# A change to a kernel

A Trainium2 kernel in raw Bass. Each change is traced through the code before it is run; then its result is given, and at the end why.

## The inputs

From the reference program:

~~~python
kernel_name = 'mk_macaron_d1_jaxref_r8_01b902'
~~~

The reference program's inputs, by name, type and shape:

~~~text
L0_attn_x: float32 [1, 1024, 256]
L0_attn_ln1_g: float32 [256]
L0_attn_ln1_b: float32 [256]
L0_attn_ln2_g: float32 [256]
L0_attn_ln2_b: float32 [256]
L0_attn_tm_g: float32 [256]
L0_attn_tm_b: float32 [256]
L0_attn_time_decay: float32 [256]
L0_attn_time_first: float32 [256]
L0_attn_Wk: float32 [256, 256]
L0_attn_Wv: float32 [256, 256]
L0_attn_Wr: float32 [256, 256]
L0_attn_Wo: float32 [256, 256]
L0_attn_bo: float32 [256]
L0_attn_cm_g: float32 [256]
L0_attn_cm_b: float32 [256]
L0_attn_Wck: float32 [256, 1024]
L0_attn_Wcv: float32 [1024, 256]
L0_attn_Wcr: float32 [256, 256]
L0_ffn_norm1_w: float32 [256]
L0_ffn_norm2_w: float32 [256]
L0_ffn_wq: float32 [256, 2048]
L0_ffn_wk: float32 [256, 512]
L0_ffn_wv: float32 [256, 512]
L0_ffn_wo: float32 [2048, 256]
L0_ffn_gate_w: float32 [256, 8]
L0_ffn_w1: float32 [8, 256, 512]
L0_ffn_w3: float32 [8, 256, 512]
L0_ffn_w2: float32 [8, 512, 256]
~~~

## The kernel

This version passes the check below. Parts that the changes do not touch are left out, as marked.

~~~python
from contextlib import ExitStack
import numpy as np
import concourse.bass as bass
from concourse import mybir
F32 = mybir.dt.float32
F32R = mybir.dt.float32r
BF16 = mybir.dt.bfloat16
F16 = mybir.dt.float16
I32 = mybir.dt.int32
U32 = mybir.dt.uint32
ALU = mybir.AluOpType
ACT = mybir.ActivationFunctionType
# ... lines 13 to 15 left out
NT, DC = T // P, D // P
HEADS, KVH, HD = 16, 4, 128
REP = HEADS // KVH
# ... lines 19 to 24 left out
HALF = 512
# ... lines 26 to 46 left out
def group_order(more, opening=False, carry=False):
    steps = {}
    def add(engine, step, us, place, *before):
        steps[step] = (engine, us, place + DUE.get(step[0], 0.0), [x for x in before if x in steps])
    blocks = [("kk", 1, DUE["q1"] - DUE["q1_each"])] if opening else []
    blocks += [("q1", k, DUE["q1"] + DUE["q1_each"] * k) for k in range(REP)]
    if more:
        blocks += [("q0", k, DUE["q0"] + DUE["q0_each"] * k) for k in range(REP)] + [("k", 0, 6.9), ("k", 1, 7.1)]
# ... lines 55 to 67 left out
    for i in range(NT + (EARLY if more else 0)):
        for hd in range(REP if i >= EARLY else 0):
            w = (i % NT + 1) * P
            add("PE", ("scores", i, hd), scores_us(w), i - 0.8 + 0.2 * hd, ("scores", i, hd - 1), ("scores", i - 1, REP - 1),
                ("turn", i - 2, i - 2), ("exp", i - 2, hd))
            add("DVE", ("max", i, hd), 0.08 + w / 990, i - 0.8 + 0.2 * hd, ("scores", i, hd), ("max", i, hd - 1),
                ("max", i - 1, REP - 1), ("attn_low", i - 4, 0))
            add("ACT", ("exp", i, hd), 0.24 + w / 1200, i - 0.8 + 0.2 * hd, ("max", i, hd), ("exp", i, hd - 1),
                ("exp", i - 1, REP - 1))
        if i >= NT:
            continue
        for j in range(i + 1):
# ... lines 80 to 82 left out
            bank, ring = m_of.get(m - 2, (-1, -1)), m_of.get(m - 3, (-1, -1))
            last = m_of.get(m - 1, (-1, -1))
            add("PE", ("turn", i, j), 0.44, at, ("exp", i, REP - 1), ("low", *bank), ("values", *ring), ("turn", *last))
# ... lines 86 to 90 left out
        if not more and i == NT - 1:
            for t in range(NT):
                at = NT - 1 + (t + 1) / NT
                add("PE", ("hT", t, 0), 0.22, at, ("added", t, 1), ("exp", NT - 1, REP - 1), ("hT", t - 1, 0), ("hT_out", t - 3, 0))
                add("ACT", ("hT_out", t, 0), 0.33, at, ("hT", t, 0), ("hT_out", t - 1, 0))
                add("PE", ("gate", t, 0), 0.25, at, ("hT_out", t, 0), ("gate", t - 1, 0))
    for n, (w, k, at) in enumerate(blocks):
        before = [(what, *blocks[n - 1][:2]) for what in ("project", "crossed", "straight", "rotated")] if n else [None] * 4
        two = [(what, *blocks[n - 2][:2]) for what in ("rotated",)] if n > 1 else [None]
        free = {"kk": None, "q1": None, "q0": ("scores", 3, REP - 1), "k": ("scores", NT - 1, REP - 1)}[w]
        add("PE", ("project", w, k), 1.39, at, before[0], free, ("w_split", 0, 0) if w in ("q0", "k") else None)
        add("ACT", ("crossed", w, k), 1.22, at, ("project", w, k), before[1], two[0])
        add("DVE", ("straight", w, k), 0.6, at, ("crossed", w, k), before[2])
        add("Pool", ("rotated", w, k), 5.34, at, ("crossed", w, k), ("straight", w, k), before[3])
        if (w, k) == ("q1", REP - 1) and more:
            add("Pool", ("w_split", 0, 0), 5.4, at + 0.1, ("project", w, k), ("rotated", w, k))
    if opening:
        for t in range(4, NT):
# ... lines 109 to 111 left out
            add("ACT", ("v_high", t, 0), 0.6, place, ("v", t, 0), ("v_high", t - 1, 0))
            add("DVE", ("v_low", t, 0), 0.69, place, ("v_high", t, 0), ("v_low", t - 1, 0))
            for i in range(t, NT):
                later.append((("values", i, t), ("v_low", t, 0)))
        later += [(("values", 1, 0), ("v_low", 6, 0)), (("scores", 4, 0), ("v_low", 5, 0))]
    for step in steps:
        if step[0] == "scores" and step[1] == 4:
            later.append((step, ("rotated", "q1", step[2])))
        if step[:2] == ("scores", NT):
            later += [(step, ("rotated", "q0", hd)) for hd in range(REP)] + [(step, ("rotated", "k", 0))]
    for step, before in later:
        steps[step][3].append(before)
    leaves = {"scores": ["exp"], "project": ["straight"], "v": ["v_low"]}
    free_at = dict.fromkeys(("PE", "ACT", "DVE", "Pool"), 0.0)
    done, orders, slots = {}, {e: [] for e in free_at}, []
    while len(done) < len(steps):
        best = None
        for step, (engine, us, at, before) in steps.items():
            if step in done or any(x not in done for x in before):
                continue
            start = max([free_at[engine]] + [done[x] + (HOP if steps[x][0] != engine else 0.07 * (engine != "PE")) for x in before])
            if step[0] in leaves and len(slots) >= 2:
                user = slots[-2]
                left = [(what, *user[1:]) for what in leaves[user[0]]]
                if any(x not in done for x in left):
                    continue
                start = max([start] + [done[x] + HOP for x in left])
            rank = (max(start, free_at[engine] + SLACK[engine]), at, start)
            if best is None or rank < best[0]:
                best = (rank, start, step)
        _, start, step = best
        engine, us, _, _ = steps[step]
        done[step] = free_at[engine] = start + us
        orders[engine].append(step)
        if step[0] in leaves:
            slots.append(step)
    return orders, max(done.values())
EARLY = 2
def scores_at(i):
    w = (i + 1) * P
    if w <= HALF:
        return 0, [(0, w)]
    if w - HALF > P:
        return 0, [(0, HALF), (HALF, w)]
    return HALF - w // 2, [(0, w // 2), (w // 2, w)]
DUE = {"q1": 0.52, "q1_each": 0.55, "q0": 12.79, "q0_each": -0.87, "scores": -0.1, "max": 3.51, "exp": -10.28,
       "turn": 0.18, "high": -18.47, "low": 9.71, "values": 14.03, "attn_high": 10.81, "attn_low": 8.77, "out": 2.86,
       "added": -8.89, "project": 0.44, "crossed": 3.72, "straight": -8.98, "rotated": -8.26}
SLACK = {"PE": 0.08, "ACT": 0.49, "DVE": 0, "Pool": 0.19}
def slot_users(order):
    found, n, last = {}, 0, [None, None]
    for step in order["PE"]:
        if step[0] in ("scores", "project") or step == ("v", NT - 1, 0):
            found[step] = (n % 2, last[n % 2])
            last[n % 2] = step
            n += 1
    return found, last
_first = [("k", 0)] + [("q0", k) for k in range(REP)]
V_BANK = [4, 5, 7, 6, 1, 3, 7]
# ... lines 171 to 201 stand in the diff
C_TOKEN = C_SLOT + NS * E
C_CHOICE = C_TOKEN + NT
C_SPARE = C_CHOICE + TOPK * NT
C_PLACE = C_SPARE + NS
C_LEFT = C_PLACE + P
C_TILE = C_LEFT + NT
C_ALL = C_TILE + 24
CHOICES = TOPK * NT
def constants():
    inv = (1.0 / THETA ** (np.arange(0, HD, 2, dtype=np.float32) / np.float32(HD))).astype(np.float32)
    ang = np.arange(T, dtype=np.float32)[None, :] * inv[:, None]
    cos, sin = np.cos(ang).astype(np.float32), np.sin(ang).astype(np.float32)
    rope = np.concatenate([np.concatenate([cos, cos]), np.concatenate([-sin, sin])], axis=1)
    ident = np.eye(P, dtype=np.float32)
    r = np.arange(P)
    mask = np.where(r[None, :] <= r[:, None], 0.0, -BIG).astype(np.float32)
    before = (r[:, None] < r[None, :]).astype(np.float32) / P
    small = np.zeros((P, C_ALL), np.float32)
    e = np.arange(E)
    small[:, C_KEY:C_KEY + E] = E - e
    small[:, C_THR:C_THR + E * E] = np.tile(np.where(e == 0, -1, e), E)
    small[:, C_BEFORE:C_BEFORE + E * E] = (e[None, :] < e[:, None]).ravel()
    small[:, C_SLOT:C_TOKEN] = np.repeat(np.arange(NS), E)
    small[:, C_TOKEN:C_CHOICE] = r[:, None] + P * np.arange(NT)
    small[:, C_CHOICE:C_SPARE] = 1 + r[:, None] + P * np.arange(CHOICES)
    small[:, C_SPARE:C_PLACE] = T + r[:, None]
    small[:, C_PLACE:C_LEFT] = -r[None, :] / P
    small[:, C_TILE:C_TILE + NS] = ROUND + np.arange(NS)
    small[:, C_LEFT:C_TILE] = T - 1 - r[:, None] - P * np.arange(NT)
    return {
        "c_rope": np.ascontiguousarray(rope, np.float32),
        "c_square": np.ascontiguousarray(np.concatenate([ident, mask, before], axis=1)),
        "c_small": small,
    }
def macaron(nc, a, out, scratch):
    rows_dram, sum_dram = scratch
    sums = [sum_dram, out.rearrange("a t d -> (a t) d")]
    with ExitStack() as ctx:
        def sb(name, shape, dt=F32, c=ctx):
            return c.enter_context(nc.sbuf_tensor(name, shape, dt))
        def sem(name):
            return ctx.enter_context(nc.semaphore(name))
        ps = ctx.enter_context(nc.psum_tensor("ps", [P, 8, 512], F32))
        h = sb("h", [P, NT, D])
        rope = sb("rope", [P, 2, T])
        with ExitStack() as phase:
            sb("x_place", [P, NT, D], c=phase)
            xs = sb("xs", [P, 2, D], c=phase)
            ys = sb("ys", [P, 2, D], c=phase)
            xsT = sb("xsT", [P, 2, 2, DC, P], F32R, c=phase)
            hid = sb("hid", [P, 2, F], c=phase)
            hidT = sb("hidT", [P, 2, F], c=phase)
        with ExitStack() as phase:
            sb("x_place_too", [P, 2 * NT, D], c=phase)
            cr_high = sb("cr_high", [P, DC, D], F32R, c=phase)
            u = sb("u", [P, D], c=phase)
            vmix = sb("vmix", [P, DC], c=phase)
            keep = sb("keep", [P, DC], c=phase)
            moment = sb("moment", [P, 4, NT, 2], c=phase)
# ... lines 261 to 272 left out
        square = sb("square", [P, 3, P])
        ident = square[:, 0, :]
        square16 = sb("square16", [P, 3, P], BF16)
        ones16 = sb("ones16", [P, P], BF16)
        ones16x4 = ones16[:].rearrange("p (o n) -> p o n", o=1).broadcast_to([P, 4, P])
# ... lines 278 to 294 left out
        with ExitStack() as phase:
# ... lines 296 to 299 left out
            straight = sb("straight", [P, 2, HALF], c=phase)
            crossed = sb("crossed", [P, 2, HALF], c=phase)
# ... lines 302 to 313 left out
        wv_in = straight
# ... lines 315 to 325 left out
            both = sb("both", [P, NT, E], BF16, c=phase)
# ... lines 327 to 355 left out
        with ExitStack() as phase:
# ... lines 357 to 367 left out
            kT_high = sb("kT_high", [P, IC, HALF], F32R, c=phase)
            kT_low = sb("kT_low", [P, IC, HALF], F32R, c=phase)
# ... lines 370 to 379 left out
        crossed4 = [crossed[:, 0, :], crossed[:, 1, :], probs[:, 0, 2, EARLY * P:EARLY * P + HALF],
                    probs[:, 0, 0, EARLY * P:EARLY * P + HALF]]
        straight4 = probs[:, 1, :, EARLY * P:EARLY * P + HALF]
        N1, N2, TMG, TMB, CMG, CMB, TF, TD = range(8)
        OUTER, FIRST_NORM, INNER, LAST_NORM = range(4)
        S = {}
        for name in (
            "square_in consts_in x_in x_read bd_ready onehot_ready ys_low x_sum x_ready stored scales_ready y_dve first_key rope_late x_in_last cols_in n1_in rope_in saved_late qkv_in wo_in saved base_in spare_in halved halves_in added ids_ready "
            "h_ready owner_ready dve_step consts_ready var_ready std_ready y_ready turned xT_ready "
            "w_split wo_split projected_qk v_done_ps wv_in wv_high wv_low cross_ready straight_ready rotated qk_ready v_high v_low "
            "sines_in qk_sum qk_high "
# ... lines 391 to 416 left out
        def softmax_n(gg, i, hd):
            if gg % KVH == 0 and i < EARLY:
                return gg * SOFT + (hd * EARLY + i if hd < REP else EARLY * REP)
# ... lines 420 to 422 left out
        class Group:
            def __init__(self, f, g, order):
# ... lines 425 to 427 left out
                self.qk0 = 10 * KVH * f + (0 if first else len(_first) + 10 * g + (1 if g else 0))
                self.qk = {}
                for step in order["PE"]:
                    if step[0] == "project":
                        self.qk[step[1:]] = len(self.qk)
            def slot(self, step):
                return self.users[step][0]
            def v_bank(self, t):
                return V_BANK[t] if t < len(V_BANK) else 2 * self.slot(("v", t, 0))
            def terms(self, block):
# ... lines 438 to 440 left out
                r = self.qk0 - len(_first) * (self.gg // KVH + 1) + n
                return straight[:, r % 2, :], crossed[:, r % 2, :]
# ... lines 443 to 446 left out
        def qk_place(what, k):
            if what in ("k", "kk"):
                return REP * HD, k, keysT[:, :, k * HALF:(k + 1) * HALF]
            half = int(what[1])
            return k * HD, half, queriesT[:, :, k, half * HALF:(half + 1) * HALF]
        block = ctx.enter_context(nc.Block())
        @block.sync
        def _(sp):
# ... lines 455 to 466 left out
            def attention_weights(f):
                def load(g, first=False):
# ... lines 469 to 471 left out
                    if first:
                        sp.dma_start(square[:], a["c_square"].rearrange("p (k n) -> p k n", k=3)).then_inc(S["square_in"], 16)
# ... lines 474 to 477 left out
                        sp.dma_start(rope[:, :, 0:HALF], rope_dram[:, :, 0:HALF]).then_inc(S["rope_in"], 16)
                    if g == 0:
                        sp.dma_start(wv_in[:], wv_d).then_inc(S["wv_in"], 16)
                    if first:
                        sp.dma_start(rope[:, :, HALF:], rope_dram[:, :, HALF:]).then_inc(S["rope_late"], 16)
# ... lines 483 to 553 left out
        def _(pool):
# ... lines 555 to 560 left out
            def group(f, g, order):
                grp = Group(f, g, order)
                for what, i, k in order["Pool"]:
# ... lines 564 to 569 left out
                    _, half, dst = qk_place(i, k)
                    n, (direct, across) = grp.qk_n((i, k)), grp.terms((i, k))
                    pool.wait_ge(S["cross_ready"], n + 1)
                    r = n - len(_first) * (f + 1)
                    pool.tensor_tensor(across, across, rope[:, 1, half * HALF:(half + 1) * HALF], ALU.mult
# ... lines 575 to 611 left out
            def attention(f):
# ... lines 613 to 617 left out
                pool.wait_ge(S["qk_ready"], 10 * KVH * f + len(_first))
                pool.wait_ge(S["h_ready"], NT * (f + 1))
                pool.wait_ge(S["consts_ready"], 1)
# ... lines 621 to 658 left out
        def _(act):
# ... lines 660 to 664 left out
            def group(f, g, order):
                grp = Group(f, g, order)
                gg = grp.gg
                for what, i, k in order["ACT"]:
                    if what == "crossed":
                        n, (_, across), s = grp.qk_n((i, k)), grp.terms((i, k)), grp.slot(("project", i, k))
                        scale = SCALE if i in ("k", "kk") else 1.0
                        act.wait_ge(S["projected_qk"], n + 1)
                        if order is FIRST and grp.qk[i, k] >= 4:
                            act.wait_ge(S["qk_sum"], len(_first) * f + grp.qk[i, k] - 3)
# ... lines 675 to 683 left out
                    if what == "qk_high":
                        (direct, _), (_, _, dst) = grp.terms((i, k)), qk_place(i, k)
                        act.wait_ge(S["qk_sum"], len(_first) * f + grp.qk[i, k] + 1)
                        act.activation(dst[:, 0], direct, ACT.Copy).then_inc(S["qk_high"], 1)
                    if what == "late_sqrt":
                        stream_sqrt(1)
                        act.activation(half[:, 1:2], half[:, 0:1], ACT.Exp)
                    if what == "late_y":
                        take_y(f, i)
                    if what == "late_high":
                        token_high(f, 1, i)
                    if what == "v_high":
                        act.wait_ge(S["v_done_ps"], NT * f + i + 1)
                        act.activation(values[:, 0, i, :], ps[:, grp.v_bank(i), :], ACT.Copy).then_inc(S["v_high"], 1)
                    if what == "exp":
                        n, w, slot_n = softmax_n(gg, i, k), (i % NT + 1) * P, grp.slot(("scores", i, k))
                        m, r = (i % 2) * REP + k, (i % 4) * REP + k
                        at, _ = scores_at(i % NT)
# ... lines 702 to 737 left out
            def token_high(f, half, c):
                act.wait_ge(S["n1_in"], 16)
                act.wait_ge(S["turned"], NT * f + 4 * half + 4)
                act.activation(tokT[:, 0, c, half * HALF:(half + 1) * HALF], ps[:, 2 * c + half, :], ACT.Copy,
# ... lines 742 to 877 left out
            def take(half):
                act.wait_ge(S["z_turned"], 1 + half)
                for c in range(DC):
                    act.activation(xT[:, c, 1 + half * HALF:1 + (half + 1) * HALF], ps[:, 4 + 2 * half + c, :], ACT.Identity,
                                   scale=cols[:, c, TMG:TMG + 1], bias=cols[:, c, TMB:TMB + 1]).then_inc(S["xT_taken"], 1)
            def mix_shifted(half):
                place = slice(half * HALF, (half + 1) * HALF)
# ... lines 885 to 890 left out
            def high(half):
                for c in range(DC):
                    place = slice(1 + half * HALF, 1 + (half + 1) * HALF)
# ... lines 894 to 971 left out
        def _(dve):
            steps = [0]
            def link(ins):
                steps[0] += 1
                ins.then_inc(S["dve_step"], 1)
                dve.wait_ge(S["dve_step"], steps[0])
            n_std = [0]
            late = [0]
            def stream_norms(half):
                n_std[0] += 1
                cols4 = slice(4 * half, 4 * half + 4)
                for t in range(4 * half, 4 * half + 4):
                    last = dve.bn_aggr(meanvar[:, t, :], stats[:, t, :])
                link(last)
                link(dve.tensor_scalar(var[:, 0, cols4], meanvar[:, cols4, 1], EPS, None, ALU.add))
                link(dve.reciprocal(std[:, 0, cols4], var[:, 0, cols4]))
                link(dve.tensor_tensor(var[:, 1, cols4], meanvar[:, cols4, 1], std[:, 0, cols4], ALU.mult))
                dve.tensor_scalar(var[:, 1, cols4], var[:, 1, cols4], EPS, None, ALU.add).then_inc(S["var_ready"], 1)
                return n_std[0]
            def scales(half, n):
                cols4 = slice(4 * half, 4 * half + 4)
                dve.wait_ge(S["std_ready"], n)
                link(dve.reciprocal(rstd[:, :, cols4], std[:, :, cols4]))
                link(dve.tensor_tensor(std[:, 0, cols4], rstd[:, 0, cols4], rstd[:, 1, cols4], ALU.mult))
                dve.scalar_tensor_tensor(out=std[:, 1, cols4], in0=meanvar[:, cols4, 0], scalar=-1.0, in1=std[:, 0, cols4],
                                         op0=ALU.mult, op1=ALU.mult).then_inc(S["scales_ready"], 1)
            def take_h(t):
                dve.tensor_scalar(h[:, t, :], x[:, t, :], meanvar[:, t, 0:1], rstd[:, 0, t:t + 1],
                                  ALU.subtract, ALU.mult).then_inc(S["h_ready"], 1)
            def token_low(f, half, c):
                place = slice(half * HALF, (half + 1) * HALF)
                dve.wait_ge(S["n1_in"], 16)
                dve.wait_ge(S["tokT_high"], 4 * f + 2 * half + c + 1)
                dve.scalar_tensor_tensor(
                    out=tokT[:, 1, c, place], in0=ps[:, 2 * c + half, :], scalar=cols[:, c, N1:N1 + 1],
                    in1=tokT[:, 0, c, place].bitcast(F32), op0=ALU.mult, op1=ALU.subtract).then_inc(S["xT_ready"], 2)
            def value_weights(f):
                dve.wait_ge(S["wv_high"], f + 1)
                dve.tensor_tensor(w_v[:, 1], wv_in[:], w_v[:, 0].bitcast(F32), ALU.subtract).then_inc(S["wv_low"], 1)
            dve.memset(ones[:], 1.0)
            dve.memset(causal[:, 0:T - P], 0.0)
            dve.memset(half[:], 0.5)
            link(dve.memset(ones16[:], 1.0 / P))
            def attention(f):
                if f == 0:
                    dve.wait_ge(S["x_in"], 16)
                    for t in range(NT // 2):
                        last = dve.bn_stats(stats[:, t, :], x[:, t, :])
                    link(last)
                    scales(0, stream_norms(0))
                    for t in range(Y_DVE):
                        dve.tensor_scalar(y[:, t, :], x[:, t, :], meanvar[:, t, 0:1], std[:, 0, t:t + 1],
                                          ALU.subtract, ALU.mult).then_inc(S["y_dve"], 1)
                    dve.wait_ge(S["first_key"], 1)
                    dve.tensor_tensor(w_qkv[:, 1, :, REP * HD:], w_in[:, :, REP * HD:], w_qkv[:, 0, :, REP * HD:].bitcast(F32),
                                      ALU.subtract).then_inc(S["first_key"], 1)
                    for t in range(NT // 2):
                        take_h(t)
                    for c in range(DC):
                        token_low(f, 0, c)
                    dve.wait_ge(S["x_in_last"], 16)
                    for t in range(NT // 2, NT):
# ... lines 1034 to 1046 stand in the diff
                    dve.wait_ge(S["consts_in"], 16 * 2)
                    dve.wait_ge(S["cols_in"], 16 * 7)
                    dve.tensor_copy(token_ids[:], small[:, C_TOKEN:C_CHOICE]).then_inc(S["ids_ready"], 1)
                    for c in range(DC):
                        dve.tensor_scalar(gate[:, c, :], gate[:, c, :], cols[:, c, N2:N2 + 1], None, ALU.mult
                                          ).then_inc(S["gate_ready"], 1)
                for g in range(1, KVH - 1):
                    group(f, g, ORDERS[True])
                group(f, KVH - 1, ORDERS[False])
                dve.wait_ge(S["out_added"], REP * NT * KVH * (f + 1))
            def group(f, g, order):
                grp = Group(f, g, order)
                gg = grp.gg
                for what, i, k in order["DVE"]:
                    if what == "straight":
                        n, (direct, _), s = grp.qk_n((i, k)), grp.terms((i, k)), grp.slot(("project", i, k))
                        _, half, _ = qk_place(i, k)
                        dve.wait_ge(S["cross_ready"], n + 1)
                        if order is FIRST and grp.qk[i, k] >= 4:
                            dve.wait_ge(S["qk_ready"], n - 3)
                        dve.scalar_tensor_tensor(out=direct, in0=ps[:, 2 * s, :],
                                                 scalar=SCALE if i in ("k", "kk") else 1.0,
                                                 in1=rope[:, 0, half * HALF:(half + 1) * HALF],
                                                 op0=ALU.mult, op1=ALU.mult).then_inc(S["straight_ready"], 1)
                    if what == "times_sines":
                        n, (_, across) = grp.qk_n((i, k)), grp.terms((i, k))
                        dve.tensor_tensor(across, across, rope[:, 1, 0:HALF], ALU.mult).then_inc(S["sines_in"], 1)
                    if what == "qk_sum":
                        n, (direct, across) = grp.qk_n((i, k)), grp.terms((i, k))
                        dve.wait_ge(S["sines_in"], len(_first) * f + grp.qk[i, k] + 1)
                        dve.wait_ge(S["straight_ready"], n + 1)
                        dve.tensor_tensor(direct, direct, across, ALU.add).then_inc(S["qk_sum"], 1)
                    if what == "qk_low":
                        n, (direct, _), (_, _, dst) = grp.qk_n((i, k)), grp.terms((i, k)), qk_place(i, k)
# ... lines 1081 to 1086 stand in the diff
                        take_h(i)
                    if what == "late_low":
                        token_low(f, 1, i)
                    if what == "v_low":
                        dve.wait_ge(S["v_high"], NT * f + i + 1)
                        dve.tensor_tensor(values[:, 1, i, :], ps[:, grp.v_bank(i), :], values[:, 0, i, :].bitcast(F32), ALU.subtract
                                          ).then_inc(S["v_low"], 1)
                    if what == "max":
                        s, w, m = 2 * grp.slot(("scores", i, k)), (i % NT + 1) * P, (i % 2) * REP + k
                        dve.wait_ge(S["scores_ready"], softmax_n(gg, i, k) + 1)
                        at, _ = scores_at(i % NT)
                        row = ps[:, s:s + 2, :].rearrange("p b n -> p (b n)")[:, at:at + w]
                        dve.tensor_tensor_reduce(out=row, in0=row, in1=causal[:, T - w:T], scale=-1.0, scalar=LARGEST,
                                                 op0=ALU.add, op1=ALU.min, accum_out=negmax[:, m:m + 1]
                                                 ).then_inc(S["max_ready"], 1)
                    if what == "low":
                        m = turns_before(i) + k
                        dve.wait_ge(S["probsT_high"], TURNS * gg + m + 1)
                        dve.tensor_tensor(probsT[:, m % 3, 1, :], ps[:, 4 + m % 2, :], probsT[:, m % 3, 0, :].bitcast(F32),
                                          ALU.subtract).then_inc(S["probsT_low"], 1)
                    if what == "attn_low":
                        m = (i % 4) * REP
                        dve.wait_ge(S["attnT_high"], NT * gg + i + 1)
                        dve.tensor_tensor(attnT[:, i % 2, 1, :], ps[:, 6 + i % 2, :], attnT[:, i % 2, 0, :].bitcast(F32),
                                          ALU.subtract).then_inc(S["attnT_low"], 1)
                        dve.reciprocal(rowinv[:, m:m + REP], rowsum[:, m:m + REP]).then_inc(S["rowinv_ready"], 1)
                    if what == "added":
                        m = (i % 4) * REP
                        dve.wait_ge(S["rowinv_ready"], NT * gg + i + 1)
                        dve.wait_ge(S["out_ps"], 2 * (NT * gg + i) + k + 1)
                        for hd in (2 * k, 2 * k + 1):
                            if hd:
                                dve.wait_ge(S["out_added"], REP * (NT * gg + i) + hd)
                            dve.scalar_tensor_tensor(out=h[:, i % NT, :], in0=ps[:, out_bank(i, k, order), (hd % 2) * D:(hd % 2 + 1) * D],
                                                     scalar=rowinv[:, m + hd:m + hd + 1], in1=h[:, i % NT, :],
                                                     op0=ALU.mult, op1=ALU.add).then_inc(S["out_added"], 1)
                        if k == 1 and order is ORDERS[False] and i >= 0:
                            dve.wait_ge(S["out_added"], REP * (NT * gg + i + 1))
                            dve.scalar_tensor_tensor(out=w_in[:, 0, 0:D], in0=h[:, i, :], scalar=1.0 / D, in1=h[:, i, :],
                                                     op0=ALU.mult, op1=ALU.mult, accum_out=var[:, 1, i:i + 1]
                                                     ).then_inc(S["squared"], 1)
            def route(f):
                bc = lambda ap: ap.rearrange("p (t o) -> p t o", o=1).broadcast_to([P, NT, E])
                keys = small[:, C_KEY:C_KEY + E].rearrange("p (o e) -> p o e", o=1).broadcast_to([P, NT, E])
                dve.wait_ge(S["logits_ps"], f + 1)
                logits = ps[:, 3, 0:NT * E].rearrange("p (t e) -> p t e", t=NT)
                for k in range(TOPK):
                    src = logits if k == 0 else work[:]
                    if k == 1:
                        n_std[0] += 1
                        dve.wait_ge(S["std_ready"], n_std[0])
                        dve.reciprocal(rstd[:, 0:1, :], std[:, 0:1, :]).then_inc(S["rstd_ready"], 1)
                        link(dve.scalar_tensor_tensor(out=work[:], in0=pick[:, 0], scalar=-BIG, in1=logits,
                                                      op0=ALU.mult, op1=ALU.add))
                    link(dve.tensor_reduce(top[:, k, :], src, AX.X, ALU.max))
                    link(dve.tensor_tensor(pick[:, k], src, bc(top[:, k, :]), ALU.is_equal))
                    link(dve.tensor_tensor(pick[:, k], pick[:, k], keys, ALU.mult))
                    link(dve.tensor_reduce(key[:], pick[:, k], AX.X, ALU.max))
                    link(dve.tensor_tensor(pick[:, k], pick[:, k], bc(key[:]), ALU.is_equal))
                dve.tensor_tensor(both[:], pick[:, 0], pick[:, 1], ALU.add).then_inc(S["pick_ready"], 1)
# ... lines 1147 to 1316 left out
            def mix(half):
                place, next_place = slice(half * HALF, (half + 1) * HALF), slice(1 + half * HALF, 1 + (half + 1) * HALF)
# ... lines 1319 to 1346 left out
            def low(half):
                place = slice(1 + half * HALF, 1 + (half + 1) * HALF)
# ... lines 1349 to 1374 left out
            def rwkv():
# ... lines 1376 to 1399 left out
                def gated(n, step):
                    dve.wait_ge(S["dve_step"], step)
# ... lines 1402 to 1430 left out
                for c in range(DC):
                    last = dve.tensor_tensor(Wvg[:, c, :], ps[:, c, 0:D], Wvg[:, c, :], ALU.mult)
                last.then_inc(S["z_sum"], 1)
                value_weight_low(1)
                edge_low()
                dve.wait_ge(S["vs_ps"], 1)
                dve.tensor_copy(vmix[:], ps[:, 2, 0:DC]).then_inc(S["vmix_ready"], 1)
                mix(1)
                dve.wait_ge(S["u_done"], 1)
                link(dve.tensor_tensor(u[:], ps[:, 3, 0:D], rows[:, 4, :], ALU.add))
                wide = u[:].rearrange("p (o d) -> p o d", o=1).broadcast_to([P, 2, D])
                g0 = gate(0)
                g1 = gate(1)
                gated(0, g0)
                gated(1, g1)
                dve.wait_ge(S["r_used"], 2)
                moments(INNER, h, range(0, 4))
                c0 = spread(INNER, 0)
                step = centred(INNER, h, 2, range(0, 4))
                g2 = gate(2)
                invert(INNER, 0, c0)
                dve.wait_ge(S["dve_step"], step)
                d0 = affine(INNER, 0, 3, 0)
                g3 = gate(3)
                invert(LAST_NORM, 0, d0)
                shift(LAST_NORM, 0)
                gated(2, g2)
                gated(3, g3)
                dve.wait_ge(S["r_used"], 4)
                moments(INNER, h, range(4, NT))
                c1 = spread(INNER, 1)
                low(0)
                step = centred(INNER, h, 2, range(4, NT))
                squares(0)
                invert(INNER, 1, c1)
                dve.wait_ge(S["dve_step"], step)
                d1 = affine(INNER, 0, 3, 1)
                add_h(0)
                add_h(1)
                invert(LAST_NORM, 1, d1)
                shift(LAST_NORM, 1)
                gated_value(0)
                gated_value(1)
                low(1)
                gated_value(2)
                add_h(2)
                add_h(3)
                link(gated_value(3))
                squares(1)
                first_half = stream_norms(0)
                dve.wait_ge(S["w_split"], 2 * KVH + 1)
                dve.tensor_tensor(w_qkv[:, 1], w_in[:], w_qkv[:, 0].bitcast(F32), ALU.subtract).then_inc(S["w_split"], 1)
                scales(0, first_half)
                gated_value(4)
                for t in range(NT // 2):
                    take_h(t)
                gated_value(5)
                for c in range(DC):
                    token_low(1, 0, c)
# ... lines 1490 to 1496 stand in the diff
            attention(1)
            moe(1)
        @block.tensor
        def _(pe):
            def spin(n, bank=4):
                for _ in range(n):
                    pe.matmul(ps[:, bank, :], ones16[:], ones16x4, start=True, stop=True)
            def turn_tokens(f, t):
                if f == 0 and t < Y_DVE:
                    pe.wait_ge(S["y_dve"], t + 1)
                else:
                    pe.wait_ge(S["y_ready"], NT * f + t + 1 - Y_DVE)
                for c in range(DC):
                    last = pe.transpose(ps[:, 2 * c + t // 4, (t % 4) * P:(t % 4 + 1) * P], y[:, t, c * P:(c + 1) * P], ident)
                last.then_inc(S["turned"], 1)
            def attention(f):
                if f == 0:
                    pe.wait_ge(S["dve_step"], 1)
                    spin(OPENING_SPINS[0])
                    pe.wait_ge(S["square_in"], 16)
                    for t in range(NT // 2):
                        turn_tokens(f, t)
                    spin(OPENING_SPINS[1])
                pe.wait_ge(S["xT_ready"], NT * f + 4)
                group(f, 0, FIRST)
                group(f, 0, SECOND)
                for g in range(1, KVH - 1):
                    group(f, g, ORDERS[True])
                group(f, KVH - 1, ORDERS[False])
            def products(dst, lhsT, rhs, start, stop):
                pe.matmul(dst, lhsT[0], rhs[0], start=start, stop=False)
                pe.matmul(dst, lhsT[1], rhs[0], start=False, stop=False)
                return pe.matmul(dst, lhsT[0], rhs[1], start=False, stop=stop)
            def parts(tensor, *index):
                index += (slice(None),) * (len(tensor.shape) - 2 - len(index))
                return [tensor[(slice(None), part) + index] for part in range(2)]
            def group(f, g, order):
                grp = Group(f, g, order)
                gg = grp.gg
                every = slice(None)
                for step in order["PE"]:
                    what, i, k = step
                    if step in grp.users:
                        (s, user), of = grp.users[step], grp
                        if user is None and order is not FIRST:
                            of = Group(f, 0, FIRST) if g == 0 else Group(f, g - 1, SECOND if g == 1 else ORDERS[True])
                            user = of.last[s]
                        if user is not None and user[0] == "scores":
                            pe.wait_ge(S["exp_done"], softmax_n(of.gg, user[1], user[2]) + 1)
                        elif user is not None and user[0] == "v":
# ... lines 1547 to 1552 stand in the diff
                        if i == 0:
                            pe.wait_ge(S["wv_low"], f + 1)
                            if f:
                                pe.wait_ge(S["cv_used"], NT)
                        if i == 4:
                            pe.wait_ge(S["xT_ready"], NT * (f + 1))
                        if i == 6:
                            pe.wait_ge(S["v_low"], NT * f + 3)
                        for c in range(DC):
                            last = products(ps[:, grp.v_bank(i), :], parts(tokT, c, slice(i * P, (i + 1) * P)), parts(w_v, c),
                                            c == 0, c == DC - 1)
                        last.then_inc(S["v_done_ps"], 1)
                    if what == "project":
                        if order is FIRST and i == "k" and f == 0:
                            pe.wait_ge(S["first_key"], 2)
                        else:
                            pe.wait_ge(S["w_split"], 2 * (gg + (1 if i in ("q1", "kk") or order is FIRST else 2)))
                        col, half, _ = qk_place(i, k)
                        for c in range(DC):
                            last = products(ps[:, 2 * s, :], parts(w_qkv, c, slice(col, col + HD)),
                                            parts(tokT, c, slice(half * HALF, (half + 1) * HALF)), c == 0, c == DC - 1)
                        last.then_inc(S["projected_qk"], 1)
                    if what == "scores":
                        if order is FIRST and i == 0:
                            pe.wait_ge(S["qk_ready"], 10 * gg + k + 2)
                        elif i % NT == 0 and k == 0 and order is not FIRST:
                            pe.wait_ge(S["qk_ready"], 10 * (gg + i // NT) + 5)
                        if i == 4:
                            pe.wait_ge(S["qk_ready"], 10 * gg + 6 + k + 1)
                            if g == 0:
                                pe.wait_ge(S["v_low"], NT * f + 6)
                        i %= NT
                        w = (i + 1) * P
                        q = parts(queriesT, k, slice(i * P, (i + 1) * P))
                        at, cuts = scores_at(i)
                        pair = ps[:, 2 * s:2 * s + 2, :].rearrange("p b n -> p (b n)")
                        for n, (lo, hi) in enumerate(cuts):
                            last = products(pair[:, at + lo:at + hi], q, parts(keysT, slice(lo, hi)), True, True)
                        last.then_inc(S["scores_ready"], 1)
                    if what == "turn":
                        m = turns_before(i) + k
                        if m < 2 and g == 0:
                            pe.wait_ge(S["v_low"], NT * f + m + 1)
                        if k == 0:
                            pe.wait_ge(S["exp_done"], softmax_n(gg, i, REP))
                        if m >= 2:
                            pe.wait_ge(S["probsT_low"], TURNS * gg + m - 1)
                        for hd in range(REP):
                            last = pe.transpose(ps[:, 4 + m % 2, hd * P:(hd + 1) * P],
                                                probs[:, i % 2, hd, k * P:(k + 1) * P], ident)
                        last.then_inc(S["turn_done"], 1)
                    if what == "values":
                        m = turns_before(i) + k
                        pe.wait_ge(S["probsT_low"], TURNS * gg + m + 1)
                        if g == 0 and k == i:
                            pe.wait_ge(S["v_low"], NT * f + (4, 7, 7, 7, 7, 7, 7, 8)[i])
                        if k == 0 and (g or i >= 2):
                            pe.wait_ge(S["out_added"], REP * (NT * gg + i - 1))
                        last = products(ps[:, 6 + i % 2, :], parts(values, k, slice(g * HD, (g + 1) * HD)), [probsT[:, m % 3, 0], probsT[:, m % 3, 1]],
                                        k == 0, k == i)
# ... lines 1613 to 1694 left out
            def moe(f):
                spin(SPINS[0])
                pe.wait_ge(S["pick_ready"], f + 1)
                pe.matmul(ps[:, 1, 0:NT * E], square16[:, 2, :], both[:].rearrange("p t e -> p (t e)"), start=True, stop=False)
                for s in range(1, NT):
                    pe.matmul(ps[:, 1, s * E:NT * E], ones16[:], both[:, 0:NT - s, :].rearrange("p t e -> p (t e)"),
                              start=False, stop=(s == NT - 1))
                for t in range(NT):
                    last = pe.matmul(ps[:, 1, 128:128 + E], ones16[:], both[:, t, :], start=(t == 0), stop=(t == NT - 1))
                last.then_inc(S["routing_ps"], 1)
                spin(SPINS[1])
# ... lines 1706 to 1710 left out
                spin(SPINS[2])
# ... lines 1712 to 1748 left out
            def turn_normed(n, t, bank):
                pe.wait_ge(S["z_ready"], n + 1)
                for c in range(DC):
                    last = pe.transpose(ps[:, bank + c, (t % 4) * P:(t % 4 + 1) * P], y[:, t, c * P:(c + 1) * P], ident)
# ... lines 1753 to 1775 left out
            def squares_in(th):
                for ic in range(IC):
# ... lines 1778 to 1782 left out
                    for c in range(DC):
                        place, key_of = slice(th * HALF, (th + 1) * HALF), slice(ic * P, (ic + 1) * P)
# ... lines 1785 to 1809 left out
            def rwkv():
# ... lines 1811 to 1814 left out
                spin(SPINS[3], 6)
# ... lines 1816 to 1836 left out
                spin(SPINS[4], 0)
# ... lines 1838 to 1840 left out
                spin(SPINS[5], 0)
# ... lines 1842 to 1883 left out
~~~

## The check

Each version is built for the chip and then run in the instruction-level simulator with its race detector on. The run must end, and the outputs must be finite and agree with the reference within bounds. A version can fail by a data race, a semaphore race, a deadlock, NaN or inf, wrong values, a read of memory that it has not written, or a refusal by the build. The simulator fills memory that was never written with NaN and refuses most reads of bytes that still belong to an earlier tile.

## Change 1, to the kernel above

~~~diff
--- before.py
+++ after.py
@@ -171,31 +171,33 @@
 def opening():
     pe, act, dve, pool = [], [], [], []
     blocks, early = len(_first), len(_first) + REP
+    late = range(NT // 2, NT)
+    def rotate(n):
+        return [(step, *_first[n]) for step in ("straight", "times_sines", "qk_sum")]
+    def lows(*which):
+        return [("qk_low", *_first[n]) for n in which]
     for n in range(blocks):
-        pe += [("project", *_first[n])]
-        pe += [("v", n - 1, 0)] if n in (1, 2) else []
-    pe += [("late_turn", t, 0) for t in range(NT // 2, NT)]
-    pe += [("v", 2, 0)]
-    for k in range(REP):
+        pe += [("project", *_first[n])] + ([("v", n - 1, 0)] if n in (1, 2) else [])
+    pe += [("spin", 6, 5), ("scores", 0, 0)] + [("late_turn", t, 0) for t in late] + [("v", 2, 0), ("scores", 1, 0)]
+    for k in range(1, REP):
+        pe += [("spin", 6, 4)] if k < REP - 1 else [("v", 3, 0)]
         pe += [("scores", i, k) for i in range(EARLY)]
-        pe += [("v", 3 + k, 0)] if k < REP - 1 else []
-    for n in range(early):
-        act += [("crossed", *_first[n])] if n < blocks else []
-        act += [("late_sqrt", 0, 0)] if n == 0 else []
-        act += [("qk_high", *_first[n - 1])] if 0 <= n - 1 < blocks else []
-        act += [("late_y", t, 0) for t in (2 * n, 2 * n + 1)] if n in (2, 3) else []
-        act += [("late_high", c, 0) for c in range(DC)] if n == 4 else []
-        act += [("exp", i, n - 4) for i in range(EARLY) if 0 <= n - 4 < REP]
-        act += [("v_high", n - 5, 0)] if 0 <= n - 5 < 4 else []
-        dve += [("straight", *_first[n]), ("times_sines", *_first[n])] if n < blocks else []
-        dve += [("late_scales", 0, 0)] if n == 0 else []
-        dve += [("qk_sum", *_first[n])] if n < blocks else []
-        dve += [("qk_low", *_first[n - 1])] if 0 <= n - 1 < blocks else []
-        dve += [("late_low", c, 0) for c in range(DC)] if n == 4 else []
-        dve += [("late_h", NT // 2, 0)] if n == 4 else []
-        dve += [("max", i, n - 4) for i in range(EARLY) if 0 <= n - 4 < REP]
-        dve += [("v_low", n - 5, 0)] if 0 <= n - 5 < 4 else []
-        dve += [("late_h", t, 0) for t in range(NT // 2 + 1, NT)] if n == early - 2 else []
+    pe += [("v", 4, 0), ("v", 5, 0)]
+    for n in range(blocks):
+        act += [("crossed", *_first[n])]
+        act += [("qk_high", *_first[n - 1])] if 0 < n < blocks - 1 else []
+        act += [("late_sqrt", 0, 0)] if n == 2 else []
+        act += [("late_y", t, 0) for t in late] if n == 3 else []
+    act += [("qk_high", *_first[3]), ("exp", 0, 0), ("qk_high", *_first[4]), ("exp", 1, 0), ("v_high", 0, 0)]
+    act += [("exp", 0, 1), ("late_high", 0, 0), ("exp", 1, 1), ("v_high", 1, 0), ("late_high", 1, 0)]
+    act += [("exp", i, k) for k in range(2, REP) for i in range(EARLY)] + [("v_high", 2, 0), ("v_high", 3, 0)]
+    dve += rotate(0) + rotate(1) + lows(0) + [("late_norms", 0, 0)]
+    dve += rotate(2) + lows(1) + [("late_scales", 0, 0)]
+    dve += rotate(3) + lows(2) + [("late_h", NT // 2, 0), ("max", 0, 0)]
+    dve += rotate(4) + [("max", 1, 0)] + lows(3) + [("max", 0, 1), ("max", 1, 1)] + lows(4)
+    dve += [("v_low", 0, 0), ("max", 0, 2), ("late_low", 0, 0), ("max", 1, 2), ("v_low", 1, 0)]
+    dve += [("max", 0, 3), ("late_low", 1, 0), ("max", 1, 3), ("v_low", 2, 0), ("v_low", 3, 0)]
+    dve += [("late_h", t, 0) for t in late[1:]]
     return {"PE": pe, "ACT": act, "DVE": dve, "Pool": pool}
 FIRST = opening()
 C_KEY, C_THR, C_BEFORE, C_SLOT = 0, 8, 72, 136
@@ -1034,13 +1036,12 @@
                         last = dve.bn_stats(stats[:, t, :], x[:, t, :])
                     link(last)
                     value_weights(f)
-                    late[0] = stream_norms(1)
                     dve.wait_ge(S["square_in"], 16)
-                    dve.tensor_copy(square16[:], square[:]).then_inc(S["consts_ready"], 1)
                     link(dve.tensor_copy(causal[:, T - P:T], square[:, 1, :]))
                     dve.wait_ge(S["rope_in"], 16)
                 group(f, 0, FIRST)
                 if f == 0:
+                    dve.tensor_copy(square16[:], square[:]).then_inc(S["consts_ready"], 1)
                     dve.wait_ge(S["rope_late"], 16)
                 group(f, 0, SECOND)
                 if f == 0:
@@ -1081,6 +1082,8 @@
                         dve.wait_ge(S["qk_high"], len(_first) * f + grp.qk[i, k] + 1)
                         dve.tensor_tensor(dst[:, 1], direct, dst[:, 0].bitcast(F32), ALU.subtract
                                           ).then_inc(S["qk_ready"], 1)
+                    if what == "late_norms":
+                        late[0] = stream_norms(1)
                     if what == "late_scales":
                         scales(1, late[0])
                     if what == "late_h":
@@ -1490,7 +1493,6 @@
                 value_weights(1)
                 gated_value(6)
                 link(gated_value(7))
-                late[0] = stream_norms(1)
             attention(0)
             moe(0)
             rwkv()
@@ -1547,6 +1549,8 @@
                             pe.wait_ge(S["v_low"], NT * f + user[1] + 1)
                         elif user is not None:
                             pe.wait_ge(S["straight_ready"], of.qk_n(user[1:]) + 1)
+                    if what == "spin":
+                        spin(k, i)
                     if what == "late_turn":
                         turn_tokens(f, i)
                     if what == "v":
~~~

### Trace

1. Hunks.
- `opening()`: new PE, ACT and DVE orders for `FIRST`. It adds `spin` steps on bank 6, moves `scores` ahead of `late_turn` and moves `late_high`/`late_low` later. It touches PSUM banks 0-7 and the semaphores `qk_ready`, `turned`, `exp_done`, `v_low`.
- DVE `attention`: `stream_norms(1)` is removed. The `square16` copy (`consts_ready`) moves after `group(f, 0, FIRST)`.
- DVE `group`: new step `late_norms` (`var_ready`, `n_std`).
- `rwkv`: `stream_norms(1)` is removed.
- PE `group`: new step `spin(k, i)`.

2. Orders, taking NT = 8 (`V_BANK` has 7 entries and the values wait table has 8), DC = 2, with `_first` = k0, q0, q1, q2, q3.
- PE: proj k, proj q0, v0, proj q1, v1, proj q2, proj q3, spin, scores(0,0), turns 4-7, v2, scores(1,0), spin, scores(0,1), (1,1), spin, (0,2), (1,2), v3, (0,3), (1,3), v4, v5.
- `slot_users` alternates slots: k→0, q0→1, q1→0, q2→1, q3→0, scores(0,0)→1, (1,0)→0, (0,1)→1, (1,1)→0, and so on.
- Slot 0 is banks 0-1 and slot 1 is banks 2-3.
- `scores_at(0)` gives `0, [(0, 128)]` and `scores_at(1)` gives `0, [(0, 256)]`. So scores(0,k) lands in bank 2 and scores(1,k) in bank 0.

3. Banks of the late turns. `turn_tokens` writes `ps[:, 2 * c + t // 4, ...]`; for t = 4..7 that is banks 1 and 3. `token_high(f, 1, c)` and `token_low(f, 1, c)` read `2 * c + half`, also banks 1 and 3. Does an early score overwrite them before they are read? By step 2 the early scores touch only banks 0 and 2, and projections write `2 * s`, also 0 and 2. The two sets are disjoint.

4. Cycles on PE's waits.
- scores(0,0) waits `qk_ready` ≥ 2 and `straight_ready` for q2. On DVE, `lows(0)`, `lows(1)` and `rotate(3)` all precede max(0,0).
- proj q3 waits on straight q1, which DVE issues in `rotate(2)`.
- straight q3 has `grp.qk` = 4 and waits `qk_ready` ≥ n − 3 = 1, already met by `lows(0)`.
- ACT crossed q3 waits `qk_sum` ≥ 1, from `rotate(0)`.
- The late turns wait on `y_ready` from `late_y`. That step follows `late_sqrt` on ACT and needs `late_scales`.
- The chain on that path: DVE late_norms (`var_ready`), ACT crossed q1, qk_high q0, late_sqrt, then DVE `rotate(2)`, `lows(1)`, late_scales. `lows(1)` needs qk_high q0, which sits before late_sqrt, so no cycle forms.
- ACT late_y sits before crossed q3, and late_scales precedes `rotate(4)`, so that also resolves.

5. Middle trips.
- scores(1,0) has user proj q3 and waits straight q3 in `rotate(4)`. That comes after max(0,0), which needs only scores(0,0).
- ACT exp(0,0) needs max(0,0), and qk_high q3 needs `rotate(4)`; both arrive.
- scores(0,1) waits `qk_ready` ≥ 3 (`lows(2)`) and exp(0,0).
- scores(0,2) waits ≥ 4: `lows(3)` comes after max(1,0).
- scores(0,3) waits ≥ 5: `lows(4)` comes after max(1,1).
- `softmax_n` gives hd·2 + i, and the scores, max and exp orders all run (0,0), (1,0), (0,1), ..., (1,3). The counts match.
- The late_low steps need late_high 0 (after exp(0,1)) and late_high 1 (after exp(1,1)). v4 waits `xT_ready` ≥ 8, reached at late_low 1, which follows max(0,3) and is independent of v4.
- No deadlock appears.

6. Query reads. scores(1,k) has no `qk_ready` wait of its own, but scores(0,k) precedes it on PE with that wait, so its reads of `queriesT` are covered.

7. Does the spin on bank 6 disturb a value tile?
- `spin(k, i)` with (6, 5) runs 5 matmuls into bank 6. `V_BANK` puts v0→4, v1→5, v2→7, v3→6, v4→1, v5→3.
- All three spins precede v3, and v3 opens with `start=True`. The Trainium skill, page "PSUM — Partial Sum Buffer", states that matmuls start and complete in program order, so v3's result stands.
- v_high 3 waits `v_done_ps` ≥ 4.
- `ones16` was written before `pe.wait_ge(S["dve_step"], 1)`, which is met at the linked memset.

8. Bank 6 at f = 1. The printed `take(half)` reads banks 4 + 2·half + c, so banks 6 and 7 for half 1. The spin comes after `pe.wait_ge(S["xT_ready"], NT * f + 4)`, after v0's wait `cv_used` ≥ NT and after five projections. `cv_used` marks a late point of `rwkv`. Before the change v3 wrote bank 6 without a wait of its own, but later in the stream and behind more ACT and DVE progress. The spin inherits from proj q3 the wait on straight q1, which follows all of DVE's `rwkv`. Through crossed q1 it also follows all earlier ACT work. The lines with the last readers of bank 6 in `rwkv` are left out.

9. v4 and v5 overwrite banks 1 and 3. v4 waits `xT_ready` ≥ NT·(f+1). That count comes from `token_low` (+2 each), and each of those waits on `tokT_high`. Both readers have finished at that point, and v5 follows v4 on PE.

10. Buffers reused by exp. `crossed4[2]` and `crossed4[3]` and `straight4` lie in `probs[...]` from column 256 upward. The early exps write widths 128 and 256, columns below 256, so they do not overlap `rotate(4)` while it is still running. q3 reuses a ring slot of block 0, and the printed waits `qk_sum` ≥ 1 and `qk_ready` ≥ n − 3 guard that.

11. Moved `stream_norms(1)`.
- It reads `stats[:, 4:8]`. At f = 0 these were written before `link(last)`. At f = 1 the writer lines are left out, but many DVE instructions and the `link(gated_value(7))` come before it.
- `n_std` order is unchanged: no other increment falls between the old and new place.
- It writes `var[:, 1, 4:8]` and `std[:, 0, 4:8]`, which no half-0 step reads.
- `late_h` 4 follows late_scales after `rotate(3)`. The `rstd` write was linked inside `scales`, and `meanvar` was linked in `stream_norms`.

12. Moved `square16` copy. It still follows `dve.wait_ge(S["square_in"], 16)`. Pool waits `consts_ready` ≥ 1 after `qk_ready` and `h_ready`. `FIRST` has an empty Pool list, and nothing printed in `FIRST` depends on Pool past that wait. PE reads `square16` in `moe` after `pick_ready`, a later DVE increment. Any other waiter on `consts_ready` is in left-out lines.

13. Same-bank engine pairs.
- exp waits on max, and scores wait on the slot user's `exp_done`, which implies max.
- v_low waits `v_high`. v_high 0 to 3 stay in order and match the `NT * f + i + 1` counts.
- `times_sines` has no wait of its own but follows `straight`, which waits `cross_ready`.
- `late_sqrt` now sits after qk_high q0 and changes no PSUM access.

14. Weighing. No cycle, bank overlap or count mismatch shows in the printed lines. The riskiest new access is the early spin into bank 6 at f = 1. It is ordered behind the `cv_used` wait and the `straight_ready` wait of proj q3, and v3's `start=True` follows it. The next risk is v4/v5 over the late-turn banks, closed by `pe.wait_ge(S["xT_ready"], NT * (f + 1))`. The remaining doubt is a race in left-out lines. The forecast is a pass.

Verdict before the run: it passes the check (chance of passing: 70 in 100).

### Result

The version passed the check. It also gave the right result on a Trainium2 chip.

## Why change 1 passed

A near version failed with a data race:

~~~text
PsumBankConflict: PSUM bank conflict (core 0): DVE READ(ps) and the earlier PE WRITE(ps) both use PSUM bank 0, partitions 0-31, and nothing orders them: the earlier instruction is PE instruction #114 and engine DVE is only synchronized with PE instructions through #103.
Prior Instruction I-9502 :  PE Matmult out=[dt.float32@ps_set+256:[[4096, 128], [1, 256]]] in=[dt.bfloat16@ones16_set:[[128, 128], [0, 2], [1, 128]], dt.bfloat16@ones16_set:[[128, 128], [1, 128]]] start_tensor_calc=True stop_tensor_calc=True tile_size=(128, 128) tile_position=(0, 0) 
[cut]
~~~

From that version to this one:

~~~diff
--- before.py
+++ after.py
@@ -179,7 +179,8 @@
     for n in range(blocks):
         pe += [("project", *_first[n])] + ([("v", n - 1, 0)] if n in (1, 2) else [])
-    pe += [("spin", 6, 5), ("scores", 0, 0)] + [("late_turn", t, 0) for t in late] + [("v", 2, 0), ("scores", 1, 0), ("v", 3, 0)]
+    pe += [("spin", 6, 5), ("scores", 0, 0)] + [("late_turn", t, 0) for t in late] + [("v", 2, 0), ("scores", 1, 0)]
     for k in range(1, REP):
-        pe += [("spin", 0, 5)] + [("scores", i, k) for i in range(EARLY)]
+        pe += [("spin", 6, 4)] if k < REP - 1 else [("v", 3, 0)]
+        pe += [("scores", i, k) for i in range(EARLY)]
     pe += [("v", 4, 0), ("v", 5, 0)]
     for n in range(blocks):
@@ -1503,7 +1504,4 @@
                 for _ in range(n):
                     pe.matmul(ps[:, bank, :], ones16[:], ones16x4, start=True, stop=True)
-            def spin_aside(bank, n):
-                for _ in range(n):
-                    pe.matmul(ps[:, bank, HALF // 2:], ones16[:], ones16x4[:, 0:2, :], start=True, stop=True)
             def turn_tokens(f, t):
                 if f == 0 and t < Y_DVE:
@@ -1553,5 +1551,5 @@
                             pe.wait_ge(S["straight_ready"], of.qk_n(user[1:]) + 1)
                     if what == "spin":
-                        spin_aside(i, k)
+                        spin(k, i)
                     if what == "late_turn":
                         turn_tokens(f, i)
~~~

The riskiest new access is the filler `spin`, a PE write with no wait of its own. The near version shows the cost. It issued its first `("spin", 0, 5)` after `("scores", 1, 0)`, with only `("v", 3, 0)` between them. That score step, by `slot_users` and `scores_at(1)`, fills bank 0, columns 0-255, and increments `scores_ready`. `spin_aside` then wrote `ps[:, bank, HALF // 2:]`, columns 256-511 of the same bank: I-9502, `ps_set+256`, from `ones16`. DVE, synchronized with PE through #103, read bank 0 unordered against PE #114; the reader is likely `("max", 1, 0)`, whose only wait is `scores_ready`.

The columns were disjoint. The rule, in the message and in the Trainium skill, page "PSUM — Partial Sum Buffer", is that two engines are kept apart per bank and 32-partition quadrant, whatever the addresses.

This version replaces two of the three bank-0 spins by `("spin", 6, 4)` and drops the third, so every spin in `FIRST` aims at bank 6. Bank 6 is `V_BANK[3]`, so the same line moves `("v", 3, 0)` behind the last spin. The first readers of bank 6 in `FIRST`, `v_high` 3 and, through the `v_high` count, `v_low` 3, are ordered behind `v_done_ps` ≥ NT·f + 4, raised by v3's last matmul; that page says matmuls complete in program order, so the spins have ended. v3 opens with `c == 0` as start and overwrites the filler. A whole-bank spin left after v3 would spoil v3's values (not run).

The trace in hindsight. The forecast was right. Step 7 decided it: all three spins on bank 6 precede v3, and `v_high` 3 waits `v_done_ps` ≥ 4. Step 3's map of the early scores to banks 2 and 0 also holds. Steps 8, 11 and 12 rested on left-out lines (bank 6 readers in `rwkv`, the `stats` writers at f = 1, other `consts_ready` waiters), steps 4, 10 and 13 on the unprinted waits of `late_y`, the `terms` branch for `FIRST` and the waits of exp, and step 2 inferred NT = 8 and DC = 2. The clean run with the race detector settles these doubts for the simulator; the chip run shows a right result.

To carry over. When filler matmuls are added to a PE order, list every other engine's access to the target PSUM bank around that point and find the wait that orders each; disjoint columns of one bank give no protection. Check too that the bank's next real tile is written after the last filler.
